# A change to a kernel

A Trainium2 kernel in raw Bass. Each change is traced through the code before it is run; then its result is given, and at the end why.

## The inputs

From the reference program:

~~~python
kernel_name = 'mk_decoder_postln_d2_seqx_r8_d598a5'
~~~

The reference program's inputs, by name, type and shape:

~~~text
x: float32 [32, 128, 128]
ctx_1024: float32 [32, 128, 128]
L0_attn_Wq: float32 [128, 128]
L0_attn_bq: float32 [128]
L0_attn_Wk: float32 [128, 128]
L0_attn_bk: float32 [128]
L0_attn_Wv: float32 [128, 128]
L0_attn_bv: float32 [128]
L0_attn_Wo: float32 [128, 128]
L0_attn_bo: float32 [128]
L0_attn_dist_scale: float32 []
L0_attn_W1: float32 [128, 512]
L0_attn_b1: float32 [512]
L0_attn_W2: float32 [512, 128]
L0_attn_b2: float32 [128]
L0_attn_ln1_g: float32 [128]
L0_attn_ln1_b: float32 [128]
L0_attn_ln2_g: float32 [128]
L0_attn_ln2_b: float32 [128]
L0_xattn_Wq: float32 [128, 128]
L0_xattn_bq: float32 [128]
L0_xattn_Wk: float32 [128, 128]
L0_xattn_bk: float32 [128]
L0_xattn_Wv: float32 [128, 128]
L0_xattn_bv: float32 [128]
L0_xattn_Wo: float32 [128, 128]
L0_xattn_bo: float32 [128]
L0_ffn_Wg: float32 [8, 128]
L0_ffn_W1: float32 [8, 256, 128]
L0_ffn_b1: float32 [8, 256]
L0_ffn_W2: float32 [8, 256, 128]
L0_ffn_b2: float32 [8, 256]
L0_ffn_W3: float32 [8, 128, 256]
L0_ffn_b3: float32 [8, 128]
L1_attn_w_qkv: float32 [128, 384]
L1_attn_w_proj: float32 [128, 128]
L1_attn_b_proj: float32 [128]
L1_xattn_Wi: float32 [128, 128]
L1_xattn_bi: float32 [128]
L1_xattn_Wg: float32 [128, 128]
L1_xattn_bg: float32 [128]
L1_xattn_A: float32 [128, 128]
L1_xattn_Bm: float32 [128, 128]
L1_xattn_Wo: float32 [128, 128]
L1_xattn_bo: float32 [128]
L1_xattn_decay: float32 [1, 16, 1]
L1_ffn_switch_w: float32 [128, 8]
L1_ffn_switch_b: float32 [8]
L1_ffn_w1: float32 [8, 128, 512]
L1_ffn_b1: float32 [8, 512]
L1_ffn_w2: float32 [8, 512, 128]
L1_ffn_b2: float32 [8, 128]
~~~

## The kernel

This version passes the check below. Parts that the changes do not touch are left out, as marked.

~~~python
from contextlib import ExitStack
import numpy as np
import concourse.bass as bass
from concourse import mybir
F32 = mybir.dt.float32
BF16 = mybir.dt.bfloat16
I32 = mybir.dt.int32
U32 = mybir.dt.uint32
ACT = mybir.ActivationFunctionType
ALU = mybir.AluOpType
AX = mybir.AxisListType
P = 128
BATCH = 32
SLOTS = 4
TURNS = BATCH // SLOTS
HEADS = 16
DH = P // HEADS
G = 4
VC = 32
SCALE = float(np.float32(1.0) / np.sqrt(np.float32(DH)))
EPS = 1e-5
MASKED = -1e30
WINDOW = 64
EXPERTS = 8
# ... lines 25 to 30 left out
class Chain:
    def __init__(self, eng, sem, turn, per_turn):
        self.eng, self.sem, self.turn, self.per_turn, self.count = eng, sem, turn, per_turn, 0
    def mark(self, ins):
        ins.then_inc(self.sem, 1)
        self.count += 1
        return self.sem, self.turn * self.per_turn + self.count
    def wait(self, step):
        self.eng.wait_ge(*step)
    def close(self):
        assert self.count == self.per_turn, f"per_turn should be {self.count}"
LEAD = 8
def give_leads(eng, ctx):
    for sem in ctx.led:
        eng.sem_inc(sem, LEAD)
class Phase(ExitStack):
# ... lines 47 to 50 left out
    def sem(self, name, lead=0):
        self.sems.append(self.nc.alloc_semaphore(name))
        if lead:
            self.led.append(self.sems[-1])
        return self.sems[-1]
# ... lines 56 to 58 left out
def stand_alone(eng, c):
    eng.sem_inc(c["stood"], 1)
def bcast(ap, n):
    return ap.unsqueeze(2).to_broadcast([ap.shape[0], ap.shape[1], n])
def repeat(ap, n):
    return ap.unsqueeze(1).to_broadcast([ap.shape[0], n, ap.shape[1]])
def tile_of(big, n):
    return big[:, bass.ds(n, 1), :].rearrange("p o a -> p (o a)")
def dram_tile(d, n):
    return d[bass.ds(n, 1)].rearrange("o p a -> (o p) a")
# ... lines 69 to 73 left out
ROWS = tuple((n, P) for n in ("a_bv", "a_bo", "a_b2", "ln1_g", "ln1_b", "ln2_g", "ln2_b", "x_bv", "x_bo", "l_bo")) + (
    ("iota8", EXPERTS), ("row_base", EXPERTS), ("gate1_b", EXPERTS), ("iota_tiles", TILES0), ("ds_col", 1))
PARTS = 4
def load_constants(nc, ctx, d):
    c = dict()
    loads = []
    def sb(name, shape, dt=F32):
        return ctx.enter_context(nc.sbuf_tensor("c_" + name, shape, dt))
# ... lines 82 to 88 left out
    for k in range(PARTS):
        part = slice(k * n // PARTS, (k + 1) * n // PARTS)
        loads.append((matrices[:, part], d["matrices"][:, part]))
    rows, n = packed("rows", ROWS)
    loads.append((rows[:], d["rows"].partition_broadcast(P)))
    c["a_w2"] = c["a_w2"].rearrange("p (k n) -> p k n", n=P)
    c["bias0"] = sb("bias0", [P, HEADS, P])
    loads.append((c["bias0"][:], d["head_mask"].partition_broadcast(P)))
    c["nds"] = sb("nds", [P, 1])
    c["zeros"] = sb("zeros", [P, P])
# ... lines 99 to 104 stand in the diff
    with Phase(nc) as inner:
        loaded = inner.sem("constants_loaded")
        nds_ready = inner.sem("nds_ready")
        made = inner.sem("constants_made")
        block = inner.enter_context(nc.Block())
        @block.sync
        def _(sp):
            for tile, src in loads[0::2]:
                sp.dma_start(tile, src).then_inc(loaded, 16)
        @block.scalar
        def _(act):
            for tile, src in loads[1::2]:
                act.dma_start(tile, src).then_inc(loaded, 16)
        @block.vector
        def _(dve):
            nc.vector.memset(c["zeros"][:], 0.0)
            nc.vector.memset(c["one_row"][:], 1.0)
            nc.vector.memset(c["ones"][:], 1.0)
# ... lines 123 to 128 stand in the diff
            dve.wait_ge(nds_ready, 1)
            nc.vector.scalar_tensor_tensor(out=c["bias0"][:], in0=repeat(c["dist"][:], HEADS), scalar=c["nds"][:],
                                           in1=c["bias0"][:], op0=ALU.mult, op1=ALU.add).then_inc(made, 1)
            dve.wait_ge(made, 1)
    return c
def attention_buffers(nc, ctx, tag, ps, rope=False):
    def sb(name, shape):
        return [ctx.enter_context(nc.sbuf_tensor(f"{tag}_{name}{s}", shape, F32)) for s in range(SLOTS)]
    def sem(name, lead=0):
        return ctx.sem(f"{tag}_{name}", lead)
    b = dict(ps=ps, **{name: sem(name) for name in (
        "k_done", "k_rotated", "qv_done", "k_ready", "v_ready", "scores_done", "scores_biased", "max_ready", "probs_ready",
        "probs_transposed", "probs_t_ready", "mixed", "mix_back", "rsum_ready",
        "mix_scaled", "mix_transposed", "mixT_ready", "attn_done")})
    b["mix_copied"] = [sem("mix_copied_even"), sem("mix_copied_odd")]
    b["qm"] = sb("q_by_place", [P, G, P])
    b["kg"] = sb("k_by_group", [P, G, P])
    b["va"] = sb("values", [P, HEADS, VC])
    if rope:
        b["turned"] = sb("q_k_turned", [P, 2, P])
    b["sc"] = sb("scores", [P, G, P])
    b["nmax"] = sb("neg_max", [P, G])
    b["pr"] = sb("probs", [P, G, P])
    b["pt"] = sb("probs_t", [P, G * P])
    b["ot"] = sb("mix_t", [P, G * P])
    b["rs"] = sb("rsum", [P, HEADS])
    b["mix"] = sb("mix", [P, P])
    b["mixT"] = sb("mixT", [P, P])
# ... lines 157 to 161 left out
        nc.tensor.matmul(b["ps"]["x"][s][:, 0:P], lhsT=w["wk"][:], rhs=src[s], start=True, stop=True)\
            .then_inc(b["k_done"], 1)
def pe_queries(nc, pe, b, w, q_src, kv_src, ready):
    for s in range(SLOTS):
# ... lines 166 to 172 left out
            nc.tensor.matmul(bank_y[:, 0:P], lhsT=w["wq"][:], rhs=q_src[s], start=True, stop=True)
            v = bank_y[:, P:2 * P]
        nc.tensor.matmul(v, lhsT=kv_src[s], rhs=w["wv"][:], start=True, stop=True).then_inc(b["qv_done"], 1)
def act_keys(nc, act, b, w, m):
    for s in range(SLOTS):
        act.wait_ge(b["k_rotated" if w["rope"] else "k_done"], m * SLOTS + (s + 1))
        src = b["turned"][s][:, 1, :] if w["rope"] else b["ps"]["x"][s][:, 0:P]
        for g in range(G):
            last = nc.scalar.activation(b["kg"][s][:, g, :], src, ACT.Identity, bias=w["bk_by_group"][:, g:g + 1],
                                        scale=w["mask_k"][:, g:g + 1])
        last.then_inc(b["k_ready"], 1)
def dve_queries(nc, dve, b, w, m, chain, slots=range(SLOTS)):
    for s in slots:
        dve.wait_ge(b["qv_done"], m * SLOTS + (s + 1))
        bank_x, bank_y = b["ps"]["x"][s], b["ps"]["y"][s]
        if w["rope"]:
            both = bank_y[:].rearrange("p (a u) -> p a u", u=P)
            nc.vector.tensor_tensor(b["pr"][s][:, 0:2, :], both[:, 0:2, :], repeat(w["cos"][:], 2), ALU.mult)
            step = chain.mark(nc.vector.tensor_tensor(b["pr"][s][:, 2:4, :], both[:, 2:4, :], repeat(w["sin"][:], 2), ALU.mult))
            chain.wait(step)
            nc.vector.tensor_tensor(b["turned"][s][:], b["pr"][s][:, 0:2, :], b["pr"][s][:, 2:4, :], ALU.add)\
                .then_inc(b["k_rotated"], 1)
            nc.vector.tensor_copy(b["va"][s][:, :, 0:DH], bank_x[:, 0:P].rearrange("p (h d) -> p h d", d=DH))
# ... lines 196 to 201 left out
            nc.vector.tensor_tensor(b["va"][s][:, :, 0:DH], bank_y[:, P:2 * P].rearrange("p (h d) -> p h d", d=DH),
                                    w["bv"][:].rearrange("p (h d) -> p h d", d=DH), ALU.add).then_inc(b["v_ready"], 1)
def pe_attention(nc, pe, b, w, m, first=None, first_mix=None, beside=None):
    bank_x, bank_y = b["ps"]["x"], b["ps"]["y"]
    def mix(j, s):
# ... lines 207 to 214 left out
    def scores(j, s):
# ... lines 216 to 222 left out
    def turn(j, s):
        pe.wait_ge(b["probs_ready"], m * UNITS + (SLOTS * j + s + 1))
        for g in range(G):
            last = nc.tensor.transpose(bank_x[s][:, g * P:(g + 1) * P], b["pr"][s][:, g, :], w["ident"][:])
        last.then_inc(b["probs_transposed"], 1)
# ... lines 228 to 241 left out
            last = nc.tensor.transpose(bank_x[s][:, j * P:(j + 1) * P], b["ot"][s][:, j * P:(j + 1) * P], w["ident"][:])
# ... lines 243 to 245 left out
        nc.tensor.transpose(bank_y[s][:, 0:P], b["mix"][s][:], w["ident"][:]).then_inc(b["mix_transposed"], 1)
    for s in range(SLOTS):
        pe.wait_ge(b["mixT_ready"], m * SLOTS + (s + 1))
        nc.tensor.matmul(bank_y[s][:, P:2 * P], lhsT=b["mixT"][s][:], rhs=w["wo"][:],
                         start=True, stop=True).then_inc(b["attn_done"], 1)
def act_attention(nc, act, b, m, beside=None):
    for k in range(UNITS + 1):
        if k < UNITS:
            s = k % SLOTS
            act.wait_ge(b["max_ready"], m * UNITS + (k + 1))
            for g in range(G):
                last = nc.scalar.activation(b["pr"][s][:, g, :], b["sc"][s][:, g, :], ACT.Exp,
                                            bias=b["nmax"][s][:, g:g + 1], scale=1.0)
# ... lines 259 to 273 left out
def dve_attention(nc, dve, b, w, m, chain, beside=None):
    for k in range(UNITS):
        j, s = k // SLOTS, k % SLOTS
        dve.wait_ge(b["scores_done"], m * UNITS + (k + 1))
        bias = w["bias"][:, G * j:G * j + G, :] if w["bias_by_head"] else repeat(w["bias"][:], G)
        nc.vector.tensor_tensor(b["sc"][s][:], b["ps"]["x"][s][:].rearrange("p (g u) -> p g u", g=G), bias,
                                ALU.add).then_inc(b["scores_biased"], 1)
        dve.wait_ge(b["scores_biased"], m * UNITS + (k + 1))
        nc.vector.tensor_reduce(b["nmax"][s][:], b["sc"][s][:], AX.X, ALU.max, negate=True)\
# ... lines 283 to 287 left out
        nc.vector.tensor_copy(b["ot"][s][:], b["ps"]["y"][s][:]).then_inc(b["mix_copied"][1], 1)
    for s in range(SLOTS):
        dve.wait_ge(b["mix_back"], m * SLOTS + (s + 1))
        mixed = b["ps"]["x"][s][:].rearrange("p (h c) -> p h c", c=VC)
        nc.vector.reciprocal(b["rs"][s][:], mixed[:, :, DH]).then_inc(b["rsum_ready"], 1)
        mixed = b["ps"]["x"][s][:].rearrange("p (j g c) -> p j g c", c=VC, j=G)
        dve.wait_ge(b["rsum_ready"], m * SLOTS + (s + 1))
        nc.vector.tensor_tensor(b["mix"][s][:].rearrange("p (g j d) -> p j g d", g=G, j=G), mixed[:, :, :, 0:DH],
                                b["rs"][s][:].rearrange("p (j g) -> p j g", g=G).unsqueeze(3).to_broadcast([P, G, G, DH]),
                                ALU.mult).then_inc(b["mix_scaled"], 1)
def norm_buffers(nc, ctx, tag, c):
    def sb(name, shape):
        return ctx.enter_context(nc.sbuf_tensor(f"{tag}_{name}", shape, F32))
    return dict(c=c, stats=[sb(f"stats{s}", [P, 6]) for s in range(SLOTS)], mv=sb("mean_var", [P, SLOTS, 2]),
                ve=sb("var_eps", [P, SLOTS]), rstd=sb("rstd", [P, SLOTS]),
                var_ready=ctx.sem(f"{tag}_var_ready"), rstd_ready=ctx.sem(f"{tag}_rstd_ready"))
def dve_norm_begin(nc, dve, n, chain, src, src_step, gain=None):
    steps = list(src_step)
    for s in range(SLOTS):
        chain.wait(steps[s])
        steps[s] = chain.mark(nc.vector.bn_stats(n["stats"][s][:], src[s]))
# ... lines 309 to 311 left out
        steps[s] = chain.mark(nc.vector.bn_aggr(n["mv"][:, s, :], n["stats"][s][:]))
    chain.wait(steps[-1])
    nc.vector.tensor_scalar_add(n["ve"][:], n["mv"][:, :, 1], EPS).then_inc(n["var_ready"], 1)
# ... lines 315 to 319 left out
def dve_norm_end(nc, dve, n, chain, index, src, steps, dst, offset=None, free=None, done=None):
    steps = list(steps)
    dve.wait_ge(n["rstd_ready"], index + 1)
    for s in range(SLOTS):
        if free:
            free(s)
        if offset:
            chain.wait(steps[s])
            ins = nc.vector.scalar_tensor_tensor(out=dst[s], in0=src[s], scalar=n["rstd"][:, s:s + 1], in1=offset[s],
                                                 op0=ALU.mult, op1=ALU.add)
        else:
            ins = nc.vector.tensor_scalar(dst[s], src[s], n["mv"][:, s, 0:1], n["rstd"][:, s:s + 1],
                                          ALU.subtract, ALU.mult)
# ... lines 333 to 338 left out
def dve_norm(nc, dve, n, chain, index, src, src_step, dst, affine=None, free=None, done=None):
    gain, offset = affine or (None, None)
    steps = dve_norm_begin(nc, dve, n, chain, src, src_step, gain)
    return dve_norm_end(nc, dve, n, chain, index, src, steps, dst, offset, free, done)
def pool_norm(nc, pool, n, c, index):
    pool.wait_ge(n["var_ready"], index + 1)
    nc.gpsimd.tensor_tensor(n["rstd"][:], n["ve"][:], c["minus_half"][:], ALU.pow).then_inc(n["rstd_ready"], 1)
def banks(nc, ctx, tag):
    def by_slot(name):
        return [ctx.enter_context(nc.psum_tensor(f"{tag}_bank_{name}{s}", [P, 512], F32)) for s in range(SLOTS)]
    return dict(x=by_slot("x"), y=by_slot("y"))
LOGITS, COUNTS = 2, 3
def route_buffers(nc, ctx, tag, picks):
    def sb(name, shape, dt=F32):
        return ctx.enter_context(nc.sbuf_tensor(f"{tag}_{name}", shape, dt))
    def sem(name, lead=0):
        return ctx.sem(f"{tag}_{name}", lead)
    return dict(picks=picks, logits=sb("logits", [P, SLOTS, EXPERTS]), top=sb("top", [P, SLOTS, 8]),
                at=sb("at", [P, SLOTS, 8], U32), at_f=sb("at_f", [P, SLOTS, 8]),
                hot=[sb(f"hot{q}", [P, SLOTS, EXPERTS]) for q in range(picks)],
                any=sb("any", [P, SLOTS, EXPERTS], BF16), place=sb("place", [P, SLOTS, EXPERTS]),
                put=[sb(f"put{q}", [P, SLOTS, EXPERTS]) for q in range(picks)],
                row_u=sb("row_u", [P, SLOTS, picks], U32), gap=sb("gap", [P, SLOTS, EXPERTS]),
# ... lines 362 to 367 left out
        last = nc.tensor.matmul(bank[LOGITS][:, s * EXPERTS:(s + 1) * EXPERTS], lhsT=xT[s], rhs=gate[:],
                                start=True, stop=True)
# ... lines 370 to 374 left out
        for before in range(s):
# ... lines 376 to 388 left out
        step = chain.mark(nc.vector.tensor_copy(r["logits"][:], logits))
    else:
        step = chain.mark(nc.vector.tensor_tensor(r["logits"][:], logits, repeat(gate_bias[:], SLOTS), ALU.add))
    chain.wait(step)
    stand_alone(dve, c)
    steps = [chain.mark(nc.vector.max(r["top"][:, s, :], r["logits"][:, s, :])) for s in range(SLOTS)]
# ... lines 395 to 397 left out
        step = chain.mark(nc.vector.max_index(r["at"][:, s, :], r["top"][:, s, :], r["logits"][:, s, :]))
# ... lines 399 to 403 left out
        step = chain.mark(nc.vector.tensor_tensor(r["hot"][q][:], repeat(c["iota8"][:], SLOTS),
                                                  r["at_f"][:, :, q:q + 1].to_broadcast(wide), ALU.is_equal))
# ... lines 406 to 453 left out
        def sb(name, shape, dt=F32):
            return [ctx.enter_context(nc.sbuf_tensor(f"e_{name}{s}", shape, dt)) for s in range(SLOTS)]
        def sem(name, lead=0):
            return ctx.sem("e_" + name, lead)
# ... lines 458 to 487 left out
            def load(i, s):
                sp.dma_start(xin[s][:], dram_tile(d["x"], i * SLOTS + s)).then_inc(x_loaded[s], 16)
                sp.dma_start(cin[s][:], dram_tile(d["ctx"], i * SLOTS + s)).then_inc(x_loaded[s], 16)
# ... lines 491 to 514 left out
            def front(i):
                for s in range(SLOTS):
                    pe.wait_ge(x_loaded[s], i * 32 + 32)
                    nc.tensor.transpose(ps["x"][s][:, 0:P], xin[s][:], c["ident"][:])
                    nc.tensor.transpose(ps["x"][s][:, P:2 * P], cin[s][:], c["ident"][:]).then_inc(x_transposed, 1)
                pe_keys(nc, pe, b, wa, xT, lambda s: pe.wait_ge(xT_ready, i * SLOTS + (s + 1)))
                pe_queries(nc, pe, b, wa, xT, xT, lambda s: pe.wait_ge(cross_joined, LEAD + i * SLOTS))
# ... lines 522 to 564 left out
            def front(i):
                for s in range(SLOTS):
                    act.wait_ge(x_transposed, i * SLOTS + (s + 1))
                    act.wait_ge(ctx_saved[s], LEAD + i * 16)
                    nc.scalar.activation(xc[s][:], ps["x"][s][:, 0:2 * P], ACT.Copy).then_inc(xT_ready, 1)
                act_keys(nc, act, b, wa, i * 2)
# ... lines 571 to 672 left out
        def sb(name, shape, dt=F32):
            return ctx.enter_context(nc.sbuf_tensor(f"{tag}_{name}", shape, dt))
        def sem(name, lead=0):
            return ctx.sem(f"{tag}_{name}", lead)
# ... lines 677 to 737 left out
    def sb(name, shape):
        return ctx.enter_context(nc.sbuf_tensor(name + tag, shape, F32))
# ... lines 740 to 747 left out
def phase_experts(nc, c, keep, kept, e, tag, gated, sorted_rows, out_rows, loaded):
    with Phase(nc) as ctx:
        def sb(name, shape, dt=F32):
            return [ctx.enter_context(nc.sbuf_tensor(f"{tag}_{name}{s}", shape, dt)) for s in range(SLOTS)]
        def sem(name, lead=0):
            return ctx.sem(f"{tag}_{name}", lead)
# ... lines 754 to 765 left out
        tiles = kept["tiles"]
# ... lines 767 to 773 left out
        def _(sp):
            give_leads(sp, ctx)
            def load(i, k):
                if not (isinstance(i, int) and i * SLOTS + k < SLOTS):
                    sp.wait_ge(rows_transposed, i * SLOTS + (k - SLOTS + 1))
                row = sp.value_load(kept["tile_row"][0:1, bass.ds(i * SLOTS + k, 1)], min_val=0,
                                    max_val=EXPERTS * REGION - P)
                sp.dma_start(rows[k % SLOTS][:], sorted_rows[bass.ds(row, P), :]).then_inc(rows_loaded[k % SLOTS], 16)
# ... lines 782 to 796 left out
        def _(pe):
            def turned(i, k):
# ... lines 799 to 848 left out
        def _(dve):
# ... lines 850 to 856 left out
            def gated_by(i, k):
                if gated:
                    dve.wait_ge(act_ready, i * SLOTS + (k + 1))
                    nc.vector.tensor_tensor(h[k % SLOTS][:, 0:FF0], h[k % SLOTS][:, 0:FF0], pre[k % SLOTS][:, FF0:2 * FF0],
                                            ALU.mult).then_inc(h_ready, 1)
# ... lines 862 to 903 left out
            def turn(i):
                for s in range(SLOTS):
                    act.wait_ge(pre_ready, i * SLOTS + (s + 1))
                    if gated:
                        nc.scalar.activation(h[s][:, 0:FF0], pre[s][:, 0:FF0], ACT.Silu).then_inc(act_ready, 1)
                    else:
                        nc.scalar.activation(h[s][:], pre[s][:], ACT.Gelu_apprx_tanh).then_inc(h_ready, 1)
# ... lines 911 to 913 left out
def gather_buffers(nc, ctx, tag, picks, sets=1):
    def sb(name, shape, dt=F32):
        return [ctx.enter_context(nc.sbuf_tensor(f"{tag}_{name}{h}", shape, dt)) for h in range(sets)]
    return dict(picks=picks, rows=sb("g_rows", [P, SLOTS, picks], U32), weights=sb("g_weights", [P, SLOTS, picks]),
                y=[[[ctx.enter_context(nc.sbuf_tensor(f"{tag}_g_y{h}_{q}_{s}", [P, P], F32)) for s in range(SLOTS)]
                    for q in range(picks)] for h in range(sets)],
                rows_ready=ctx.sem(f"{tag}_g_rows_ready"),
                gathered=[[ctx.sem(f"{tag}_g_gathered{h}_{s}") for s in range(SLOTS)] for h in range(sets)])
def pool_gather(nc, pool, g, c, kept, turn, src, h=0):
    nc.gpsimd.tensor_copy(g["weights"][h][:], kept["weights"][:, bass.ds(turn * SLOTS, SLOTS), :])
    nc.gpsimd.tensor_copy(g["rows"][h][:], kept["out_rows"][:, bass.ds(turn * SLOTS, SLOTS), :]).then_inc(g["rows_ready"], 1)
    pool.wait_ge(g["rows_ready"], turn + 1)
    stand_alone(pool, c)
    for s in range(SLOTS):
        for q in range(g["picks"]):
# ... lines 929 to 1110 stand in the diff
    with Phase(nc) as ctx:
        def sb(name, shape, dt=F32):
            return ctx.enter_context(nc.sbuf_tensor("n_" + name, shape, dt))
        def sem(name, lead=0):
            return ctx.sem("n_" + name, lead)
        gates, drive = sb("gates", [P, P, BATCH]), sb("drive", [P, P, BATCH])
        wi, wg, wa, wb = (sb(n, [P, P]) for n in ("wi", "wg", "wa", "wb"))
        bi, bg, decay = (sb(n, [P, 1]) for n in ("bi", "bg", "decay"))
        squares = sb("squares", [P, BATCH, P])
        mem, kept, inp, gate, part, blend = ([sb(f"{n}{k}", [P, CHUNK * P]) for k in range(2)]
                                                 for n in ("mem", "kept", "inp", "gate", "part", "blend"))
        gated = [sb(f"gated{k}", [P, BATCH]) for k in range(2)]
        pi, pg, pc = ([ctx.enter_context(nc.psum_tensor(f"n_{n}{k}", [P, 512], F32)) for k in range(2)]
# ... lines 1124 to 1138 left out
        def _(sp):
# ... lines 1140 to 1144 left out
            for k in range(CHUNKS):
                sp.dma_start(squares[:, k * CHUNK:(k + 1) * CHUNK, :],
                             scr["ctxT"][k * CHUNK:(k + 1) * CHUNK].rearrange("b p t -> p b t")).then_inc(ctx_loaded[k], 16)
        @block.vector
        def _(dve):
            nc.vector.memset(gated[0][:], 0.0).then_inc(gated_ready, 1)
            dve.wait_ge(w_loaded, 16 * 7)
            def memory(k):
# ... lines 1153 to 1161 left out
                nc.vector.tensor_tensor(kept[k % 2][:], mem[k % 2][:],
                                        xT_all[:, k * CHUNK:(k + 1) * CHUNK, :].rearrange("p b t -> p (b t)"),
                                        ALU.mult).then_inc(kept_ready, 1)
            def blended(k):
# ... lines 1166 to 1168 left out
                nc.vector.tensor_tensor(part[k % 2][:], gate[k % 2][:], inp[k % 2][:], ALU.mult).then_inc(part_ready, 1)
# ... lines 1170 to 1280 left out
        def sb(name, shape, dt=F32):
            return ctx.enter_context(nc.sbuf_tensor(f"p_{name}", shape, dt))
        def sem(name, lead=0):
            return ctx.sem("p_" + name, lead)
# ... lines 1285 to 1351 left out
            def turn(i):
                act.wait_ge(x6_transposed, i + 1)
                nc.scalar.activation(x6T[:].rearrange("p s t -> p (s t)"), x6_bank[:], ACT.Copy).then_inc(x6T_ready, 1)
                act_route(nc, act, r, i)
# ... lines 1356 to 1408 left out
        def sb(name, shape, dt=F32):
            return [ctx.enter_context(nc.sbuf_tensor(f"f_{name}{s}", shape, dt)) for s in range(SLOTS)]
        def sem(name, lead=0):
            return ctx.sem("f_" + name, lead)
# ... lines 1413 to 1422 left out
            def load(i, h):
                for s in range(SLOTS):
                    sp.dma_start(x6[h][s][:], dram_tile(scr["x6"], i * SLOTS + s)).then_inc(x6_loaded[h][s], 16)
# ... lines 1426 to 1444 left out
            def gather(i, h):
                pool_gather(nc, pool, g, c, keep["route1"], i, scr["expert_out1"], h)
# ... lines 1447 to 1532 left out
    def sb(name, shape, dt=F32):
        return ctx.enter_context(nc.sbuf_tensor("keep_" + name, shape, dt))
# ... lines 1535 to 1568 left out
def kernel(**inputs):
# ... lines 1570 to 1573 left out
    dram = {name: nc.dram_tensor("in_" + name, a.shape, mybir.dt.from_np(a.dtype), kind="ExternalInput").ap()
# ... lines 1575 to 1579 left out
~~~

## The check

Each version is built for the chip and then run in the instruction-level simulator with its race detector on. The run must end, and the outputs must be finite and agree with the reference within bounds. A version can fail by a data race, a semaphore race, a deadlock, NaN or inf, wrong values, a read of memory that it has not written, or a refusal by the build. The simulator fills memory that was never written with NaN and refuses most reads of bytes that still belong to an earlier tile.

## Change 1, to the kernel above

~~~diff
--- before.py
+++ after.py
@@ -99,6 +99,9 @@
     c["one_row"] = sb("one_row", [P, EXPERTS])
     c["tri"] = sb("tri", [P, P], BF16)
     c["ones"] = sb("ones", [P, P], BF16)
+    c["ident_bf"] = sb("ident_bf", [P, P], BF16)
+    c["causal_bf"] = sb("causal_bf", [P, P], BF16)
+    c["rope"] = sb("rope", [P, G, P])
     c["minus_half"] = sb("minus_half", [P, SLOTS])
     c["a_bk_by_group"], c["x_bk_by_group"] = sb("a_bk_by_group", [P, G]), sb("x_bk_by_group", [P, G])
     c["stood"] = nc.alloc_semaphore("stood")
@@ -123,6 +126,10 @@
             nc.vector.memset(c["minus_half"][:], -0.5)
             dve.wait_ge(loaded, 16 * len(loads))
             nc.vector.tensor_copy(c["tri"][:], c["tri_f"][:])
+            nc.vector.tensor_copy(c["ident_bf"][:], c["ident"][:])
+            nc.vector.tensor_copy(c["causal_bf"][:], c["causal"][:])
+            nc.vector.tensor_copy(c["rope"][:, 0:2, :], repeat(c["cos"][:], 2))
+            nc.vector.tensor_copy(c["rope"][:, 2:4, :], repeat(c["sin"][:], 2))
             nc.vector.tensor_scalar(c["a_bk_by_group"][:], c["mask_k"][:], c["a_bk"][:], None, ALU.mult)
             nc.vector.tensor_scalar(c["x_bk_by_group"][:], c["mask_k"][:], c["x_bk"][:], None, ALU.mult)
             nc.vector.tensor_scalar_mul(c["nds"][:], c["ds_col"][:], -SCALE).then_inc(nds_ready, 1)
@@ -929,182 +936,277 @@
             nc.gpsimd.indirect_dma_start(out=g["y"][h][q][s][:], out_offset=None, in_=src,
                                          in_offset=bass.IndirectOffsetOnAxis(ap=g["rows"][h][:, s, q:q + 1], axis=0))\
                 .then_inc(g["gathered"][h][s], 16)
-LINKS3 = 24
+def due(tick, offset):
+    n, rest = divmod(tick - offset, G)
+    return n if rest == 0 and 0 <= n < BATCH else None
+def ring(nc, ctx, name, shape, n, dt=F32):
+    return [ctx.enter_context(nc.sbuf_tensor(f"{name}_{k}", shape, dt)) for k in range(n)]
+UNITS_ALL = BATCH * G
 def phase_decode(nc, c, d, keep, scr, xT_all, experts1):
     with Phase(nc) as ctx:
-        def sb(name, shape, dt=F32):
-            return [ctx.enter_context(nc.sbuf_tensor(f"d_{name}{s}", shape, dt)) for s in range(SLOTS)]
-        def sem(name, lead=0):
-            return ctx.sem("d_" + name, lead)
-        ps = banks(nc, ctx, "d")
-        b = attention_buffers(nc, ctx, "d", ps, rope=True)
-        nrm = norm_buffers(nc, ctx, "d", c)
-        g = gather_buffers(nc, ctx, "d", 2)
-        w = dict(wq=c["l_wq"], wqp=c["l_wqp"], wk=c["l_wk"], wkp=c["l_wkp"], wv=c["l_wv"], wo=c["l_wo"], bias=c["causal"], bk_by_group=c["zeros"],
-                  bias_by_head=False, rope=True, ident=c["ident"], mask_q=c["mask_q"], mask_k=c["mask_k"],
-                  cos=c["cos"], sin=c["sin"])
-        x3, sub4, x4, x4T, x4_bo = sb("x3", [P, P]), sb("sub4", [P, P]), sb("x4", [P, P]), sb("x4T", [P, P]), sb("x4_bo", [P, P])
-        sub5, x5 = sb("sub5", [P, P]), sb("x5", [P, P])
-        x3_loaded = [sem(f"x3_loaded{s}") for s in range(SLOTS)]
-        joined, x4_ready, x4_transposed, x4T_ready = sem("joined"), sem("x4_ready"), sem("x4_transposed"), sem("x4T_ready")
-        x4_bo_ready, attn_joined = sem("x4_bo_ready"), sem("attn_joined", LEAD)
-        x5_ready, x5_transposed, x5T_ready = sem("x5_ready"), sem("x5_transposed"), sem("x5T_ready")
-        dve_step, first_step, buffers_set = sem("dve_step"), sem("first_step"), sem("buffers_set")
+        def sem(name):
+            return ctx.sem("d_" + name)
+        def tiles(name, shape, n=2):
+            return ring(nc, ctx, "d_" + name, shape, n)
+        def bank(name):
+            return ctx.enter_context(nc.psum_tensor(f"d_bank_{name}", [P, 512], F32))
+        route = keep["route0"]
+        quad = ctx.enter_context(nc.psum_tensor("d_bank_scores", [P, G, 512], F32))
+        turned_bank, mix_bank, vec_bank, act_bank = bank("turned"), bank("mix"), bank("vec"), bank("act")
+        y = [tiles("first", [P, P], 4), tiles("second", [P, P], 4)]
+        x3, sub4, x4, x4T, x4_bo = (tiles("x3", [P, P], 4), tiles("sub4", [P, P]), tiles("x4", [P, P]), tiles("x4T", [P, P]),
+                                    tiles("x4_bo", [P, P], 5))
+        halves, qk, k_place, va = (tiles("halves", [P, G, P]), tiles("q_k_rotated", [P, 2, P]), tiles("k_by_place", [P, G, P]),
+                                   tiles("values", [P, HEADS, VC], 3))
+        nmax, sc, pr, pt = tiles("neg_max", [P, G]), tiles("scores", [P, G, P]), tiles("probs", [P, G, P]), tiles("probs_t", [P, G * P])
+        ot, rs, mix, mixT = tiles("mix_t", [P, G * P]), tiles("rsum", [P, HEADS]), tiles("mix", [P, P]), tiles("mixT", [P, P])
+        sub5, x5 = tiles("sub5", [P, P]), tiles("x5", [P, P])
+        stats, mv = tiles("stats", [P, 6], 4), tiles("mean_var", [P, 2], 8)
+        ve, rstd = tiles("var_eps", [P, 1], 8), tiles("rstd", [P, 1], 8)
+        x3_loaded, gathered = [sem(f"x3_loaded{k}") for k in range(4)], [sem(f"gathered{k}") for k in range(4)]
+        joined4, x4_ready, x4_transposed, x4T_ready, x4_bo_ready = (
+            sem("joined4"), sem("x4_ready"), sem("x4_transposed"), sem("x4T_ready"), sem("x4_bo_ready"))
+        qk_done, v_done, halves_ready, v_ready, rotated, k_ready = (
+            sem("qk_done"), sem("v_done"), sem("halves_ready"), sem("v_ready"), sem("rotated"), sem("k_ready"))
+        scores_done, max_ready, shifted, probs_ready, probs_turned, probs_t_ready, mixed = (
+            sem("scores_done"), sem("max_ready"), sem("shifted"), sem("probs_ready"), sem("probs_turned"), sem("probs_t_ready"),
+            sem("mixed"))
+        mix_copied, mix_back, rsum_ready, mix_scaled, mix_turned, mixT_ready, attn_done = (
+            sem("mix_copied"), sem("mix_back"), sem("rsum_ready"), sem("mix_scaled"), sem("mix_turned"), sem("mixT_ready"),
+            sem("attn_done"))
+        joined5, x5_ready, x5_turned, x5T_ready = sem("joined5"), sem("x5_ready"), sem("x5_turned"), sem("x5T_ready")
+        var4_ready, rstd4_ready, var5_ready, rstd5_ready = (sem("var4_ready"), sem("rstd4_ready"), sem("var5_ready"),
+                                                            sem("rstd5_ready"))
+        links, buffers_set = sem("links"), sem("buffers_set")
         block = ctx.enter_context(nc.Block())
+        FIRST, LAST = -17, UNITS_ALL + 15
+        TICKS = range(FIRST, LAST)
         @block.sync
         def _(sp):
-            give_leads(sp, ctx)
-            def load(i):
-                for s in range(SLOTS):
-                    sp.dma_start(x3[s][:], dram_tile(scr["x3"], i * SLOTS + s)).then_inc(x3_loaded[s], 16)
-            load(0)
-            sp.wait_ge(joined, SLOTS)
+            def load(b):
+                if b >= 4:
+                    sp.wait_ge(joined4, b - 3)
+                sp.dma_start(x3[b % 4][:], dram_tile(scr["x3"], b)).then_inc(x3_loaded[b % 4], 16)
+            for b in range(4):
+                load(b)
+            sp.wait_ge(joined4, 1)
             load_experts(sp, keep, experts1, d, ("s_w1", "s_w2", "s_b1", "s_b2"))
-            with sp.Fori(0, TURNS - 1) as i:
-                sp.wait_ge(joined, i * SLOTS + SLOTS)
-                load(i + 1)
+            for b in range(4, BATCH):
+                load(b)
         @block.gpsimd
         def _(pool):
-            def gather(i):
-                pool_gather(nc, pool, g, c, keep["route0"], i, scr["expert_out0"])
-            def with_bias(i):
-                for s in range(SLOTS):
-                    pool.wait_ge(x4_ready, i * SLOTS + (s + 1))
-                    pool.wait_ge(attn_joined, LEAD + i * SLOTS)
-                    nc.gpsimd.tensor_tensor(x4_bo[s][:], x4[s][:], c["l_bo"][:], ALU.add).then_inc(x4_bo_ready, 1)
-            gather(0)
-            pool_norm(nc, pool, nrm, c, 0)
-            with_bias(0)
-            pool.wait_ge(joined, SLOTS)
-            stand_alone(pool, c)
-            gather(1)
-            with pool.Fori(0, TURNS - 1) as i:
-                pool_norm(nc, pool, nrm, c, i * 2 + 1)
-                pool.wait_ge(joined, i * SLOTS + 2 * SLOTS)
-                stand_alone(pool, c)
-                gather(i + 2)
-                pool_norm(nc, pool, nrm, c, i * 2 + 2)
-                with_bias(i + 1)
-            pool_norm(nc, pool, nrm, c, 2 * TURNS - 1)
-            for s in range(SLOTS):
-                pool.wait_ge(g["gathered"][0][s], 32 * (TURNS + 1))
+            def gather(b):
+                if b >= 4:
+                    pool.wait_ge(joined4, b - 3)
+                for q in range(2):
+                    nc.gpsimd.indirect_dma_start(out=y[q][b % 4][:], out_offset=None, in_=scr["expert_out0"],
+                                                 in_offset=bass.IndirectOffsetOnAxis(ap=route["out_rows"][:, b, q:q + 1], axis=0))\
+                        .then_inc(gathered[b % 4], 16)
+            for tick in TICKS:
+                if (b := due(tick, -8)) is not None:
+                    pool.wait_ge(var4_ready, b + 1)
+                    nc.gpsimd.tensor_tensor(rstd[b % 4][:], ve[b % 4][:], c["minus_half"][:, 0:1], ALU.pow)\
+                        .then_inc(rstd4_ready, 1)
+                if (b := due(tick, 9)) is not None:
+                    pool.wait_ge(var5_ready, b + 1)
+                    nc.gpsimd.tensor_tensor(rstd[4 + b % 4][:], ve[4 + b % 4][:], c["minus_half"][:, 0:1], ALU.pow)\
+                        .then_inc(rstd5_ready, 1)
+                if (b := due(tick, -3)) is not None:
+                    pool.wait_ge(halves_ready, b + 1)
+                    nc.gpsimd.tensor_tensor(qk[b % 2][:], halves[b % 2][:, 0:2, :], halves[b % 2][:, 2:4, :], ALU.add)\
+                        .then_inc(rotated, 1)
+                    pool.wait_ge(rotated, b + 1)
+                    nc.gpsimd.tensor_tensor(k_place[b % 2][:], repeat(qk[b % 2][:, 1, :], G), bcast(c["mask_q"][:], P), ALU.mult)\
+                        .then_inc(k_ready, 1)
+                if (b := due(tick, -6)) is not None:
+                    pool.wait_ge(x4_ready, b + 1)
+                    if b >= 5:
+                        pool.wait_ge(joined5, b - 4)
+                    nc.gpsimd.tensor_tensor(x4_bo[b % 5][:], x4[b % 2][:], c["l_bo"][:], ALU.add).then_inc(x4_bo_ready, 1)
+                if (b := due(tick, -17)) is not None:
+                    gather(b)
         @block.tensor
         def _(pe):
-            def front(i):
-                for s in range(SLOTS):
-                    pe.wait_ge(x4_ready, i * SLOTS + (s + 1))
-                    nc.tensor.transpose(ps["x"][s][:, 0:P], x4[s][:], c["ident"][:]).then_inc(x4_transposed, 1)
-                def ready(s):
-                    pe.wait_ge(x4T_ready, i * SLOTS + (s + 1))
-                    pe.wait_ge(attn_joined, LEAD + i * SLOTS)
-                pe_queries(nc, pe, b, w, [t[:] for t in x4T], [t[:] for t in x4T], ready)
-            def x5_turned(i, s, after_front):
-                pe.wait_ge(x5_ready, i * SLOTS + (s + 1))
-                if after_front:
-                    pe.wait_ge(b["v_ready"], i * SLOTS + (SLOTS + s + 1))
-                nc.tensor.transpose(ps["y"][s][:, 0:P], x5[s][:], c["ident"][:]).then_inc(x5_transposed, 1)
-            def turn(i, first, last):
-                if first:
-                    pe_attention(nc, pe, b, w, i)
-                else:
-                    pe_attention(nc, pe, b, w, i, first_mix=lambda s: pe.wait_ge(x5T_ready, (i - 1) * SLOTS + (s + 1)),
-                                 beside=lambda k: k < SLOTS and x5_turned(i - 1, k, True))
-                if not last:
-                    front(i + 1)
+            def mask(b, g):
+                nc.tensor.matmul(quad[:, g, :], lhsT=c["ident_bf"][:], rhs=repeat(c["causal_bf"][:], G), start=True, stop=False)
+            def scores(b):
+                pe.wait_ge(k_ready, b + 1)
+                for g in range(G):
+                    rows = slice(32 * g, 32 * g + 32)
+                    last = nc.tensor.matmul(quad[:, g, :], lhsT=qk[b % 2][rows, 0, :],
+                                            rhs=k_place[b % 2][rows, :, :].rearrange("p j u -> p (j u)"), start=False, stop=True)
+                last.then_inc(scores_done, 1)
+            def turn(u):
+                pe.wait_ge(probs_ready, u + 1)
+                for j in range(G):
+                    last = nc.tensor.transpose(turned_bank[:, j * P:(j + 1) * P], pr[u % 2][:, j, :], c["ident"][:])
+                last.then_inc(probs_turned, 1)
+            def weigh(u):
+                b, g = divmod(u, G)
+                pe.wait_ge(probs_t_ready, u + 1)
+                if g == 0:
+                    pe.wait_ge(v_ready, b + 1)
+                    if b:
+                        pe.wait_ge(mix_copied, b)
+                for j in range(G):
+                    last = nc.tensor.matmul(mix_bank[32 * j:32 * j + VC, g * P:(g + 1) * P], lhsT=va[b % 3][:, G * g + j, :],
+                                            rhs=pt[u % 2][:, j * P:(j + 1) * P], start=True, stop=True)
+                last.then_inc(mixed, 1)
             pe.wait_ge(buffers_set, 2)
-            front(0)
-            turn(0, True, False)
-            with pe.Fori(0, TURNS - 2) as i:
-                turn(i + 1, False, False)
-            turn(TURNS - 1, False, True)
-            for s in range(SLOTS):
-                x5_turned(TURNS - 1, s, False)
+            for g in range(G):
+                mask(0, g)
+            for tick in TICKS:
+                b, g = divmod(tick, G)
+                if 1 <= tick <= UNITS_ALL:
+                    weigh(tick - 1)
+                if g == G - 1 and 0 <= b + 1 < BATCH:
+                    if b >= 0:
+                        for bank in range(G):
+                            pe.wait_ge(shifted, b * G + bank + 1)
+                            mask(b + 1, bank)
+                    scores(b + 1)
+                if 0 <= tick < UNITS_ALL:
+                    turn(tick)
+                if (n := due(tick, 13)) is not None:
+                    pe.wait_ge(x5_ready, n + 1)
+                    if n + 5 <= BATCH:
+                        pe.wait_ge(v_ready, n + 5)
+                    elif n + 2 <= BATCH:
+                        pe.wait_ge(mixT_ready, n + 2)
+                    else:
+                        pe.wait_ge(x5T_ready, n)
+                    nc.tensor.transpose(act_bank[:, 0:P], x5[n % 2][:], c["ident"][:]).then_inc(x5_turned, 1)
+                if (n := due(tick, 5)) is not None:
+                    pe.wait_ge(mix_copied, n + 1)
+                    if n + 3 <= BATCH:
+                        pe.wait_ge(halves_ready, n + 3)
+                    else:
+                        pe.wait_ge(joined5, n)
+                    for k in range(G):
+                        last = nc.tensor.transpose(vec_bank[:, k * P:(k + 1) * P], ot[n % 2][:, k * P:(k + 1) * P], c["ident"][:])
+                    last.then_inc(mix_back, 1)
+                if (n := due(tick, 6)) is not None:
+                    pe.wait_ge(mix_scaled, n + 1)
+                    if n >= 2:
+                        pe.wait_ge(x5T_ready, n - 1)
+                    else:
+                        pe.wait_ge(v_ready, n + 3)
+                    nc.tensor.transpose(act_bank[:, 0:P], mix[n % 2][:], c["ident"][:]).then_inc(mix_turned, 1)
+                if (n := due(tick, 7)) is not None:
+                    pe.wait_ge(mixT_ready, n + 1)
+                    nc.tensor.matmul(vec_bank[:, 0:P], lhsT=mixT[n % 2][:], rhs=c["l_wo"][:], start=True, stop=True)\
+                        .then_inc(attn_done, 1)
+                if (n := due(tick, -5)) is not None:
+                    pe.wait_ge(x4_ready, n + 1)
+                    if n >= 3:
+                        pe.wait_ge(mixT_ready, n - 2)
+                    elif n:
+                        pe.wait_ge(v_ready, n)
+                    nc.tensor.transpose(act_bank[:, 0:P], x4[n % 2][:], c["ident"][:]).then_inc(x4_transposed, 1)
+                if (n := due(tick, -4)) is not None:
+                    pe.wait_ge(x4T_ready, n + 1)
+                    if n >= 3:
+                        pe.wait_ge(joined5, n - 2)
+                    elif n:
+                        pe.wait_ge(halves_ready, n)
+                    for k, name in enumerate(("l_wq", "l_wk", "l_wqp", "l_wkp")):
+                        last = nc.tensor.matmul(vec_bank[:, k * P:(k + 1) * P], lhsT=c[name][:], rhs=x4T[n % 2][:],
+                                                start=True, stop=True)
+                    last.then_inc(qk_done, 1)
+                    nc.tensor.matmul(act_bank[:, 0:P], lhsT=x4T[n % 2][:], rhs=c["l_wv"][:], start=True, stop=True)\
+                        .then_inc(v_done, 1)
         @block.scalar
         def _(act):
-            def front(i):
-                for s in range(SLOTS):
-                    act.wait_ge(x4_transposed, i * SLOTS + (s + 1))
-                    nc.scalar.activation(x4T[s][:], ps["x"][s][:, 0:P], ACT.Copy).then_inc(x4T_ready, 1)
-                act_keys(nc, act, b, w, i)
-            def x5T_kept(i, s):
-                act.wait_ge(x5_transposed, i * SLOTS + (s + 1))
-                nc.scalar.activation(tile_of(xT_all, i * SLOTS + s), ps["y"][s][:, 0:P], ACT.Copy).then_inc(x5T_ready, 1)
-            def turn(i, first, last):
-                act_attention(nc, act, b, i, None if first else lambda k: k < SLOTS and x5T_kept(i - 1, k))
-                if not last:
-                    front(i + 1)
-            front(0)
-            turn(0, True, False)
-            with act.Fori(0, TURNS - 2) as i:
-                turn(i + 1, False, False)
-            turn(TURNS - 1, False, True)
-            for s in range(SLOTS):
-                x5T_kept(TURNS - 1, s)
+            for tick in TICKS:
+                if (b := due(tick, -3)) is not None:
+                    act.wait_ge(v_done, b + 1)
+                    act.wait_ge(buffers_set, 2)
+                    nc.scalar.activation(va[b % 3][:, :, 0:DH], act_bank[:, 0:P].rearrange("p (h d) -> p h d", d=DH), ACT.Copy)\
+                        .then_inc(v_ready, 1)
+                if (b := due(tick, 14)) is not None:
+                    act.wait_ge(x5_turned, b + 1)
+                    nc.scalar.activation(xT_all[:, b, :], act_bank[:, 0:P], ACT.Copy).then_inc(x5T_ready, 1)
+                if (b := due(tick, 7)) is not None:
+                    act.wait_ge(mix_turned, b + 1)
+                    nc.scalar.activation(mixT[b % 2][:], act_bank[:, 0:P], ACT.Copy).then_inc(mixT_ready, 1)
+                if (b := due(tick, -4)) is not None:
+                    act.wait_ge(x4_transposed, b + 1)
+                    nc.scalar.activation(x4T[b % 2][:], act_bank[:, 0:P], ACT.Copy).then_inc(x4T_ready, 1)
+                if 0 <= tick < UNITS_ALL:
+                    act.wait_ge(shifted, tick + 1)
+                    nc.scalar.activation(pr[tick % 2][:], sc[tick % 2][:], ACT.Exp).then_inc(probs_ready, 1)
+                if 1 <= tick <= UNITS_ALL:
+                    act.wait_ge(probs_turned, tick)
+                    nc.scalar.activation(pt[(tick - 1) % 2][:], turned_bank[:], ACT.Copy).then_inc(probs_t_ready, 1)
+                if (b := due(tick, 4)) is not None:
+                    act.wait_ge(mixed, G * b + G)
+                    nc.scalar.activation(ot[b % 2][:], mix_bank[:], ACT.Copy).then_inc(mix_copied, 1)
             act.wait_ge(x5T_ready, BATCH)
         @block.vector
         def _(dve):
-            for s in range(SLOTS):
-                last = nc.vector.memset(b["va"][s][:], 0.0)
+            for k in range(3):
+                last = nc.vector.memset(va[k][:], 0.0)
             last.then_inc(buffers_set, 1)
             dve.wait_ge(buffers_set, 1)
-            for s in range(SLOTS):
-                last = nc.vector.memset(b["va"][s][:, :, DH:DH + 1], 1.0)
+            for k in range(3):
+                last = nc.vector.memset(va[k][:, :, DH:DH + 1], 1.0)
             last.then_inc(buffers_set, 1)
-            sub4_all, sub5_all = [t[:] for t in sub4], [t[:] for t in sub5]
-            def first_expert(i, chain, s):
-                dve.wait_ge(x3_loaded[s], i * 16 + 16)
-                dve.wait_ge(g["gathered"][0][s], i * 32 + 32)
-                return chain.mark(nc.vector.scalar_tensor_tensor(
-                    out=sub4[s][:], in0=g["y"][0][0][s][:], scalar=g["weights"][0][:, s, 0:1], in1=x3[s][:],
-                    op0=ALU.mult, op1=ALU.add))
-            def second_expert(i, chain, step, s):
-                chain.wait(step)
-                nc.vector.scalar_tensor_tensor(
-                    out=sub4[s][:], in0=g["y"][0][1][s][:], scalar=g["weights"][0][:, s, 1:2], in1=sub4[s][:],
-                    op0=ALU.mult, op1=ALU.add).then_inc(joined, 1)
-                return joined, i * SLOTS + (s + 1)
-            def x4_made(i, chain, index, steps):
-                def x4_free(s):
-                    if not isinstance(i, int):
-                        dve.wait_ge(x4_bo_ready, i * SLOTS)
-                dve_norm_end(nc, dve, nrm, chain, index, sub4_all, steps, [t[:] for t in x4], free=x4_free,
-                             done=(x4_ready, i, 0))
-            def turn(i, last):
-                chain = Chain(dve, dve_step, i, LINKS3)
-                steps = [None] * SLOTS
-                def next_x4(k):
-                    nonlocal steps
-                    if 2 <= k < 2 + SLOTS:
-                        steps[k - 2] = first_expert(i + 1, chain, k - 2)
-                    elif 2 + SLOTS <= k < 2 + 2 * SLOTS:
-                        steps[k - 2 - SLOTS] = second_expert(i + 1, chain, steps[k - 2 - SLOTS], k - 2 - SLOTS)
-                    elif k == 2 + 2 * SLOTS:
-                        steps = dve_norm_begin(nc, dve, nrm, chain, sub4_all, steps)
-                    elif k == 4 + 2 * SLOTS:
-                        x4_made(i + 1, chain, i * 2 + 1, steps)
-                dve_attention(nc, dve, b, w, i, chain, None if last else next_x4)
-                joins = []
-                for s in range(SLOTS):
-                    dve.wait_ge(b["attn_done"], i * SLOTS + (s + 1))
-                    dve.wait_ge(x4_bo_ready, i * SLOTS + (s + 1))
-                    nc.vector.tensor_tensor(sub5[s][:], ps["y"][s][:, P:2 * P], x4_bo[s][:], ALU.add).then_inc(attn_joined, 1)
-                    joins.append((attn_joined, LEAD + i * SLOTS + (s + 1)))
-                joins = dve_norm_begin(nc, dve, nrm, chain, sub5_all, joins)
-                if not last:
-                    dve_queries(nc, dve, b, w, i + 1, chain)
-                dve_norm_end(nc, dve, nrm, chain, 2 * TURNS - 1 if last else i * 2 + 2, sub5_all, joins,
-                             [t[:] for t in x5], done=(x5_ready, i, 0))
-                if not last:
-                    chain.close()
-            chain = Chain(dve, first_step, 0, 0)
-            steps = [first_expert(0, chain, s) for s in range(SLOTS)]
-            steps = [second_expert(0, chain, steps[s], s) for s in range(SLOTS)]
-            steps = dve_norm_begin(nc, dve, nrm, chain, sub4_all, steps)
-            x4_made(0, chain, 0, steps)
-            dve_queries(nc, dve, b, w, 0, chain)
-            with dve.Fori(0, TURNS - 1) as i:
-                turn(i, False)
-            turn(TURNS - 1, True)
+            chain = Chain(dve, links, 0, 0)
+            def statistics(k, src, slot, ready):
+                chain.wait(chain.mark(nc.vector.bn_stats(stats[k][:], src)))
+                chain.wait(chain.mark(nc.vector.bn_aggr(mv[slot][:], stats[k][:])))
+                nc.vector.tensor_scalar_add(ve[slot][:], mv[slot][:, 1:2], EPS).then_inc(ready, 1)
+            for tick in TICKS:
+                if (b := due(tick, 8)) is not None:
+                    dve.wait_ge(attn_done, b + 1)
+                    dve.wait_ge(x4_bo_ready, b + 1)
+                    nc.vector.tensor_tensor(sub5[b % 2][:], vec_bank[:, 0:P], x4_bo[b % 5][:], ALU.add).then_inc(joined5, 1)
+                    dve.wait_ge(joined5, b + 1)
+                    statistics(2 + b % 2, sub5[b % 2][:], 4 + b % 4, var5_ready)
+                if (b := due(tick, -3)) is not None:
+                    dve.wait_ge(qk_done, b + 1)
+                    if b >= 2:
+                        dve.wait_ge(rotated, b - 1)
+                    nc.vector.tensor_tensor(halves[b % 2][:], vec_bank[:].rearrange("p (a u) -> p a u", u=P), c["rope"][:],
+                                            ALU.mult).then_inc(halves_ready, 1)
+                if 0 <= tick < UNITS_ALL:
+                    b, g = divmod(tick, G)
+                    dve.wait_ge(scores_done, b + 1)
+                    bank = quad[:, g, :].rearrange("p (j u) -> p j u", j=G)
+                    nc.vector.tensor_reduce(nmax[tick % 2][:], bank, AX.X, ALU.max, negate=True).then_inc(max_ready, 1)
+                    dve.wait_ge(max_ready, tick + 1)
+                    if tick >= 2:
+                        dve.wait_ge(probs_ready, tick - 1)
+                    nc.vector.tensor_tensor(sc[tick % 2][:], bank, bcast(nmax[tick % 2][:], P), ALU.add).then_inc(shifted, 1)
+                if (b := due(tick, 6)) is not None:
+                    dve.wait_ge(mix_back, b + 1)
+                    nc.vector.reciprocal(rs[b % 2][:], vec_bank[:].rearrange("p (h c) -> p h c", c=VC)[:, :, DH])\
+                        .then_inc(rsum_ready, 1)
+                    dve.wait_ge(rsum_ready, b + 1)
+                    nc.vector.tensor_tensor(mix[b % 2][:].rearrange("p (h d) -> p h d", d=DH),
+                                            vec_bank[:].rearrange("p (h c) -> p h c", c=VC)[:, :, 0:DH],
+                                            bcast(rs[b % 2][:], DH), ALU.mult).then_inc(mix_scaled, 1)
+                if (b := due(tick, 10)) is not None:
+                    dve.wait_ge(rstd5_ready, b + 1)
+                    nc.vector.tensor_scalar(x5[b % 2][:], sub5[b % 2][:], mv[4 + b % 4][:, 0:1], rstd[4 + b % 4][:],
+                                            ALU.subtract, ALU.mult).then_inc(x5_ready, 1)
+                if (b := due(tick, -9)) is not None:
+                    dve.wait_ge(x3_loaded[b % 4], (b // 4) * 16 + 16)
+                    dve.wait_ge(gathered[b % 4], (b // 4) * 32 + 32)
+                    chain.wait(chain.mark(nc.vector.scalar_tensor_tensor(
+                        out=sub4[b % 2][:], in0=y[0][b % 4][:], scalar=route["weights"][:, b, 0:1], in1=x3[b % 4][:],
+                        op0=ALU.mult, op1=ALU.add)))
+                    nc.vector.scalar_tensor_tensor(
+                        out=sub4[b % 2][:], in0=y[1][b % 4][:], scalar=route["weights"][:, b, 1:2], in1=sub4[b % 2][:],
+                        op0=ALU.mult, op1=ALU.add).then_inc(joined4, 1)
+                    dve.wait_ge(joined4, b + 1)
+                    statistics(b % 2, sub4[b % 2][:], b % 4, var4_ready)
+                if (b := due(tick, -7)) is not None:
+                    dve.wait_ge(rstd4_ready, b + 1)
+                    if b >= 2:
+                        dve.wait_ge(x4_bo_ready, b - 1)
+                    nc.vector.tensor_scalar(x4[b % 2][:], sub4[b % 2][:], mv[b % 4][:, 0:1], rstd[b % 4][:],
+                                            ALU.subtract, ALU.mult).then_inc(x4_ready, 1)
 CHUNK = 4
 CHUNKS = BATCH // CHUNK
 def phase_recurrent(nc, c, d, scr, xT_all, states):
~~~

### Trace

1. Hunks in order.
 - Constants: adds `ident_bf` and `causal_bf` (256 B each) and `rope` (2 KiB per partition).
 - Constants, vector block: four `tensor_copy` instructions after `dve.wait_ge(loaded, ...)` fill them.
 - Helpers: `LINKS3` goes; `due`, `ring` and `UNITS_ALL` = 128 arrive.
 - `phase_decode`: the four-slot `Fori` form becomes a static pipeline over ticks -17..142. It has PSUM `quad` (4 banks) plus `turned`, `mix`, `vec` and `act`; SBUF rings of 2, 3, 4, 5 and 8; and new semaphores on all five engines.

2. Constants. The copies follow the wait on all loads, and the DVE waits `made` before the block ends, so the bytes exist before decode. `rope` holds cos in 0:2 and sin in 2:4. The `vec_bank` order is wq, wk, wqp, wkp. `halves` 0:2 + 2:4 therefore gives rotated q in `qk[:,0]` and rotated k in `qk[:,1]`, as in the old `turned[:,1]`.

3. Space. PSUM: 4 + 1 + 1 + 1 + 1 = 8 banks, the full 16 KiB per partition. SBUF: the old phase held seven 8 KiB attention sets; the new one is about 50 KiB in all, so it shrinks. Other phases grow by 2.5 KiB; their totals are not printed.

4. Layout. In `scores`, rows 32g..32g+31 of q meet `k_place[rows]`, masked by `mask_q` into place j. Bank g gets [q, (j u)] for head 4g+j. `weigh` uses `va[:, G*g+j, :]` into partitions 32j, columns 128g. After the transposes, `vec_bank` column 128g+32j+c is head 4g+j in plain order, and `mix` is written `(h d)`. The old output order `(g j d)` is the same feature order. Whether the softmax scale sits in the dropped `mask_k` depends on left-out host lines.

5. Mask accumulation. `mask` opens bank g with `start=True` over 128 partitions and 512 columns; `scores` adds with `start=False`. Are two groups open in one bank? No: each bank has one group. By the Trainium skill's PSUM page, the first matmul clears bits and sets them where it writes, so the second accumulates. The four row tiles of `scores` go to four different banks, which the rule on row tiles asks for. The moving operand is [P,4,128] against an output [P,512]: 512 elements each; the builder's view of that shape is not printed.

6. `quad` reuse. `mask(b+1, bank)` waits `shifted` >= 4b+bank+1, the DVE's last read of that bank. For b=0: 1, 2, 3, 4. Last: tick 123, b=30, values 121..124. The first masks precede any read. This closes.

7. `vec_bank`. PE writes: qk(n) at tick 4n-4, mix_back(n) at 4n+5, attn(n) at 4n+7.
 - qk(5), tick 16: the prior writer is attn(2) at 15; the wait `joined5` >= 3 covers it. qk(1) and qk(2) wait `halves_ready` n.
 - mix_back(10), tick 45: the prior writer is qk(12) at 44; the wait is `halves_ready` >= 13. For n=30 the prior is attn(29), and the wait is `joined5` >= 30.
 - attn(n) waits `mixT_ready` n+1, which descends from `mix_scaled`, the DVE's last read.
 Every writer is behind the right reader.

8. `act_bank`. Writers: x4(n) 4n-5, v(n) 4n-4, x5(n) 4n+13, mix(n) 4n+6.
 - x4(6), tick 19: prior mix(3) at 18; wait `mixT_ready` >= 4.
 - v(n): waits `x4T_ready` n+1.
 - x5(3), tick 25: prior v(7) at 24; wait `v_ready` >= 8. x5(28): n+5=33 exceeds 32; prior mix(29) at 122; wait `mixT_ready` >= 30. x5(31): prior x5(30); wait `x5T_ready` >= 31.
 - mix(4), tick 22: prior x5(2) at 21; wait `x5T_ready` >= 3. mix(0): prior v(2) at 4; wait `v_ready` >= 3.
 No bank is shared by two engines at once.

9. `turned_bank` and `mix_bank`. `turn(u)` follows `weigh(u-1)`, which waited `probs_t_ready` >= u, ACT's read of the bank. `weigh` at g=0 waits `mix_copied` >= b.

10. SBUF rings. Does `x4[b%2]` get overwritten while PE transposes x4(b-2)? The DVE waits only `x4_bo_ready` there. At that tick, 4b-7, it has already waited `qk_done` >= b for halves(b-1), and PE issued that after x4 transpose(b-2). MATMULs complete in program order per the skill's TensorE page. `x5[b%2]`, tick 4b+10: the DVE passed `attn_done` b+1, after x5(b-2) at PE tick 4b+5. `va[b%3]`: `v_done` b+1 at tick 4b-4 follows the last weigh of b-3 at 4b-8. `ot`, `pt`, `pr`, `mix` and `mixT` close by the same form. `sc`: `probs_ready` >= tick-1. `x4_bo[b%5]`: `joined5` >= b-4. `k_place` and `qk`: `halves_ready` b+1 comes after qk(b), itself after scores(b-2). `ve` and `rstd` have four places and close through `rstd4_ready` and `var4_ready`.

11. First writes. `va` is zeroed, then its ones column set; ACT waits `buffers_set` 2. Columns 9..31 stay 0, so no NaN enters the mix. `chain` waits order the two `scalar_tensor_tensor` instructions on `sub4`, and bn_stats, bn_aggr and the add; `rsum_ready`, `max_ready`, `joined4` and `rotated` order the other same-engine reads that need it.

12. DMA semaphores. `x3_loaded[k]` gets 16 per use and `gathered[k]` 32. Reuse waits `joined4` >= b-3, which follows the full earlier wait, so no two uses overlap on one semaphore. The two gathers share a semaphore, but only their total of 32 is waited.

13. Removed lines. No semaphore has a lead, so dropping `give_leads` loses nothing. `stand_alone` before the indirect DMA is gone; it only increments `stood`, with no printed waiter, so its purpose is not shown. The gather reads `route["out_rows"]` directly, without the copy into U32 `rows`; that dtype is on left-out lines.

14. Deadlock. Middle trip, ticks 16 to 19. PE 16: weigh(15) needs ACT pt(15) in tick 16, after x4T(5) (PE 15) and exp(16) (DVE 16, scores(4) at PE 15). DVE 16 first needs attn(2), PE 15. PE 17: mix_back(3) needs ot(3), ACT 16, and halves(5), DVE 17 from qk(5), PE 16. PE 18: mix(3) needs DVE 18. PE 19: scores(5) needs k_ready(5), Pool 17; attn(3) needs mixT(3), ACT 19 first item. Every edge points to an earlier place. Ends: gather(0) at -17, x5T(31) at 138, inside the range.

15. Forecast. The riskiest access is the DVE's overwrite of `x4[b%2]`, closed by `dve.wait_ge(qk_done, b + 1)` earlier in the same tick. What remains rests on unprinted facts: the place of the scale, the index dtype, and the broadcast operand of `mask`. No printed line fails, so a pass is the likelier result, with wrong values or a build refusal behind it.

Verdict before the run: it passes the check (chance of passing: 77 in 100).

### Result

The version passed the check. It also gave the right result on a Trainium2 chip.

## Why change 1 passed

A near version failed with a data race:

~~~text
PsumBankConflict: PSUM bank conflict (core 0): PE WRITE(d_bank_act) and the earlier Activation READ(d_bank_act) both use PSUM bank 7, partitions 0-31, and nothing orders them: the earlier instruction is Activation instruction #2322 and engine PE is only synchronized with Activation instructions through #2321.
Prior Instruction I-8695 : ACT Activation wait:S[d_x5_turned]>=31 out=[dt.float32@xT_all_set+3840:[[4096, 128], [1, 128]]] in=[dt.float32@d_bank_act_set:[[512, 128], [1, 128]], 0, 1, 0] func=ActivationFunctionType.Copy  update:S[d_x5T_ready]++1
[cut]
~~~

From that version to this one:

~~~diff
--- before.py
+++ after.py
@@ -1072,6 +1072,8 @@
                     if n + 5 <= BATCH:
                         pe.wait_ge(v_ready, n + 5)
+                    elif n + 2 <= BATCH:
+                        pe.wait_ge(mixT_ready, n + 2)
                     else:
-                        pe.wait_ge(mixT_ready, min(n + 2, BATCH))
+                        pe.wait_ge(x5T_ready, n)
                     nc.tensor.transpose(act_bank[:, 0:P], x5[n % 2][:], c["ident"][:]).then_inc(x5_turned, 1)
                 if (n := due(tick, 5)) is not None:
~~~

`act_bank` serves four PE writers in turn: the x4 transpose, the v matmul, the mix transpose and the x5 transpose. Each may start only after ACT has read what the previous one left. The easiest place to break is the drain, where the pattern of previous writers changes.

For x5(28) to x5(30) the previous writers are mix(29) to mix(31), and `pe.wait_ge(mixT_ready, n + 2)` waits for 30, 31 and 32. For x5(31), at tick 137, no mix(32) exists. The previous writer is x5(30), from tick 133. Its reader is the ACT copy into `xT_all`, counted on `x5T_ready`, so `pe.wait_ge(x5T_ready, n)` waits for 31.

The near version waited `min(n + 2, BATCH)`, which is 32 for n=31: the value x5(30) had already met. It said nothing about the copy of x5(30). The message names that ACT read: `wait:S[d_x5_turned]>=31`, output offset 3840 = 30*128. It does not print the PE instruction, which by the differing lines is likely the x5(31) transpose.

The rule comes from the message and from the Trainium skill's PSUM page: two engines on one bank and the same partitions must be ordered, since the hardware does not arbitrate.

The trace in hindsight. The forecast was right. Step 8 decided it: it walked the `act_bank` writers to the end and set "x5(31): prior x5(30); wait `x5T_ready` >= 31", the very wait the near version lacked. Its other counts recompute.

Step 10 has a false phrase: "The DVE waits only `x4_bo_ready` there". The code there also waits `rstd4_ready` for b+1; the `qk_done` argument stands. The step also gives `ve` and `rstd` four places; the code makes eight of each, four for each norm, and the second four close through `rstd5_ready` and `var5_ready`. Step 11's list of same-engine waits leaves out `joined5`, which orders the read of `sub5` by `bn_stats`.

Step 4 (place of the scale), step 5 (operand shape of `mask`) and step 13 (index dtype, purpose of `stand_alone`) rested on unprinted facts. The pass settles the values and the build; the chip run also gave the right result. Step 3 left the other phases' totals open, and the build settles them.

To carry over. When a static pipeline reuses one PSUM bank for several producers, list the previous writer for every trip of the drain, and check that the wait counts that writer's reader rather than a clamped count that is already met.
